# Reordering of the q and k projections and the router logits in the TensorE program of a fused attention and MoE kernel

A Trainium2 kernel in raw Bass, reviewed for correctness before it was run.

## The reference

~~~python
import numpy as np
import jax
import jax.numpy as jnp
def _softmax(x, axis=-1):
    return jax.nn.softmax(x, axis=axis)
def _gelu(x):
    return jax.nn.gelu(x, approximate=True)
def _silu(x):
    return jax.nn.silu(x)
def _sigmoid(x):
    return jax.nn.sigmoid(x)
def _layernorm(x, axis=-1, eps=1e-05):
    m = jnp.mean(x, axis=axis, keepdims=True)
    v = jnp.var(x, axis=axis, keepdims=True)
    return (x - m) / jnp.sqrt(v + eps)
def _scatter_add(tgt, idx, src, axis=0):
    return tgt.at[idx].add(src)
def _segment_sum(src, seg, n):
    return jax.ops.segment_sum(src, seg, n)
kernel_name = 'mk_seq_preln_d1_jaxref_r8_e61fa3'
def setup_inputs(seed: int=0):
    np.random.seed(seed)
    _w = jnp.asarray
    def _L0_attn_setup():
        import jax, jax.numpy as jnp
        import numpy as np
        EPS = 1e-06
        CHUNK = 128
        def _feature_map(x):
            return jax.nn.elu(x) + 1.0
        def _linear_attention(q, k, v):
            B, T, D = q.shape
            C = CHUNK
            N = T // C
            qc = q.reshape(B, N, C, D).transpose(1, 0, 2, 3)
            kc = k.reshape(B, N, C, D).transpose(1, 0, 2, 3)
            vc = v.reshape(B, N, C, D).transpose(1, 0, 2, 3)
            mask = jnp.tril(jnp.ones((C, C), bool))
            def step(carry, inp):
                key_sum, kv_sum = carry
                qi, ki, vi = inp
                A = jnp.einsum('bcd,bsd->bcs', qi, ki)
                A = jnp.where(mask, A, 0.0)
                num = jnp.einsum('bcs,bse->bce', A, vi) + jnp.einsum('bcd,bde->bce', qi, kv_sum)
                den = A.sum(-1) + jnp.einsum('bcd,bd->bc', qi, key_sum) + EPS
                out_i = num / den[..., None]
                key_sum = key_sum + ki.sum(1)
                kv_sum = kv_sum + jnp.einsum('bcd,bce->bde', ki, vi)
                return ((key_sum, kv_sum), out_i)
            init = (jnp.zeros((B, D), q.dtype), jnp.zeros((B, D, D), q.dtype))
            (key_sum, kv_sum), out = jax.lax.scan(step, init, (qc, kc, vc))
            out = out.transpose(1, 0, 2, 3).reshape(B, T, D)
            return (out, key_sum, kv_sum)
        def _reference_tuple_inner(chunk, Wq, bq, Wk, bk, Wv, bv, Wo, bo):
            q = _feature_map(chunk @ Wq.T + bq)
            k = _feature_map(chunk @ Wk.T + bk)
            v = chunk @ Wv.T + bv
            attn, key_sum, kv_sum = _linear_attention(q, k, v)
            out = attn @ Wo.T + bo
            return (out, key_sum, kv_sum)
        key = jax.random.key(seed)
        ks = jax.random.split(key, 9)
        B, T, D = (4, 256, 128)
        s = 1.0 / np.sqrt(D)
        f32 = jnp.float32
        return {'chunk': jax.random.normal(ks[0], (B, T, D), f32), 'Wq': jax.random.normal(ks[1], (D, D), f32) * s, 'bq': jnp.zeros((D,), f32), 'Wk': jax.random.normal(ks[2], (D, D), f32) * s, 'bk': jnp.zeros((D,), f32), 'Wv': jax.random.normal(ks[3], (D, D), f32) * s, 'bv': jnp.zeros((D,), f32), 'Wo': jax.random.normal(ks[4], (D, D), f32) * s, 'bo': jnp.zeros((D,), f32)}
    _L0_attn_in = _L0_attn_setup()
    def _L0_ffn_setup():
        import jax, jax.numpy as jnp
        import numpy as np
        E = 8
        TOP_K = 2
        ROUTE_SCALE = 1.0
        ALPHA = 1.702
        LIMIT = 7.0
        D = 128
        F = 128
        B, S = (2, 128)
        def swiglu(h):
            g = jnp.minimum(h[..., ::2], LIMIT)
            l = jnp.clip(h[..., 1::2], -LIMIT, LIMIT)
            return g * jax.nn.sigmoid(ALPHA * g) * (l + 1.0)
        if __name__ == '__main__':
            out = reference(**setup_inputs())
            print(out.shape, out.dtype)
        key = jax.random.key(seed)
        ks = jax.random.split(key, 16)
        sd = 1.0 / np.sqrt(D)
        sf = 1.0 / np.sqrt(F)
        return {'x': jax.random.normal(ks[0], (B, S, D), jnp.float32), 'gate_w': jax.random.normal(ks[1], (E, D), jnp.float32) * sd, 'gate_b': jax.random.normal(ks[2], (E,), jnp.float32) * 0.01, 'w1': jax.random.normal(ks[3], (E, 2 * F, D), jnp.float32) * sd, 'b1': jax.random.normal(ks[4], (E, 2 * F), jnp.float32) * 0.01, 'w3': jax.random.normal(ks[5], (E, 2 * F, D), jnp.float32) * sd, 'b3': jax.random.normal(ks[6], (E, 2 * F), jnp.float32) * 0.01, 'w2': jax.random.normal(ks[7], (E, D, F), jnp.float32) * sf, 'b2': jax.random.normal(ks[8], (E, D), jnp.float32) * 0.01, 'sw1': jax.random.normal(ks[9], (2 * F, D), jnp.float32) * sd, 'sb1': jax.random.normal(ks[10], (2 * F,), jnp.float32) * 0.01, 'sw3': jax.random.normal(ks[11], (2 * F, D), jnp.float32) * sd, 'sb3': jax.random.normal(ks[12], (2 * F,), jnp.float32) * 0.01, 'sw2': jax.random.normal(ks[13], (D, F), jnp.float32) * sf, 'sb2': jax.random.normal(ks[14], (D,), jnp.float32) * 0.01}
    _L0_ffn_in = _L0_ffn_setup()
    _d = {'L0_attn_chunk': _L0_attn_in['chunk'], 'L0_attn_Wq': _L0_attn_in['Wq'], 'L0_attn_bq': _L0_attn_in['bq'], 'L0_attn_Wk': _L0_attn_in['Wk'], 'L0_attn_bk': _L0_attn_in['bk'], 'L0_attn_Wv': _L0_attn_in['Wv'], 'L0_attn_bv': _L0_attn_in['bv'], 'L0_attn_Wo': _L0_attn_in['Wo'], 'L0_attn_bo': _L0_attn_in['bo'], 'L0_ffn_gate_w': _L0_ffn_in['gate_w'], 'L0_ffn_gate_b': _L0_ffn_in['gate_b'], 'L0_ffn_w1': _L0_ffn_in['w1'], 'L0_ffn_b1': _L0_ffn_in['b1'], 'L0_ffn_w3': _L0_ffn_in['w3'], 'L0_ffn_b3': _L0_ffn_in['b3'], 'L0_ffn_w2': _L0_ffn_in['w2'], 'L0_ffn_b2': _L0_ffn_in['b2'], 'L0_ffn_sw1': _L0_ffn_in['sw1'], 'L0_ffn_sb1': _L0_ffn_in['sb1'], 'L0_ffn_sw3': _L0_ffn_in['sw3'], 'L0_ffn_sb3': _L0_ffn_in['sb3'], 'L0_ffn_sw2': _L0_ffn_in['sw2'], 'L0_ffn_sb2': _L0_ffn_in['sb2']}
    _x0 = _d['L0_attn_chunk']
    _d['L0_attn_chunk'] = jax.random.normal(jax.random.fold_in(jax.random.key(seed), 1), (16, 512, 128), dtype=_x0.dtype)
    del _x0
    return _d
def reference(L0_attn_chunk, L0_attn_Wq, L0_attn_bq, L0_attn_Wk, L0_attn_bk, L0_attn_Wv, L0_attn_bv, L0_attn_Wo, L0_attn_bo, L0_ffn_gate_w, L0_ffn_gate_b, L0_ffn_w1, L0_ffn_b1, L0_ffn_w3, L0_ffn_b3, L0_ffn_w2, L0_ffn_b2, L0_ffn_sw1, L0_ffn_sb1, L0_ffn_sw3, L0_ffn_sb3, L0_ffn_sw2, L0_ffn_sb2):
    def _L0_attn_ref(chunk, Wq, bq, Wk, bk, Wv, bv, Wo, bo):
        import jax, jax.numpy as jnp
        import numpy as np
        EPS = 1e-06
        CHUNK = 128
        def _feature_map(x):
            return jax.nn.elu(x) + 1.0
        def _linear_attention(q, k, v):
            B, T, D = q.shape
            C = CHUNK
            N = T // C
            qc = q.reshape(B, N, C, D).transpose(1, 0, 2, 3)
            kc = k.reshape(B, N, C, D).transpose(1, 0, 2, 3)
            vc = v.reshape(B, N, C, D).transpose(1, 0, 2, 3)
            mask = jnp.tril(jnp.ones((C, C), bool))
            def step(carry, inp):
                key_sum, kv_sum = carry
                qi, ki, vi = inp
                A = jnp.einsum('bcd,bsd->bcs', qi, ki)
                A = jnp.where(mask, A, 0.0)
                num = jnp.einsum('bcs,bse->bce', A, vi) + jnp.einsum('bcd,bde->bce', qi, kv_sum)
                den = A.sum(-1) + jnp.einsum('bcd,bd->bc', qi, key_sum) + EPS
                out_i = num / den[..., None]
                key_sum = key_sum + ki.sum(1)
                kv_sum = kv_sum + jnp.einsum('bcd,bce->bde', ki, vi)
                return ((key_sum, kv_sum), out_i)
            init = (jnp.zeros((B, D), q.dtype), jnp.zeros((B, D, D), q.dtype))
            (key_sum, kv_sum), out = jax.lax.scan(step, init, (qc, kc, vc))
            out = out.transpose(1, 0, 2, 3).reshape(B, T, D)
            return (out, key_sum, kv_sum)
        def _reference_tuple_inner(chunk, Wq, bq, Wk, bk, Wv, bv, Wo, bo):
            q = _feature_map(chunk @ Wq.T + bq)
            k = _feature_map(chunk @ Wk.T + bk)
            v = chunk @ Wv.T + bv
            attn, key_sum, kv_sum = _linear_attention(q, k, v)
            out = attn @ Wo.T + bo
            return (out, key_sum, kv_sum)
        return _reference_tuple_inner(chunk, Wq, bq, Wk, bk, Wv, bv, Wo, bo)[0]
    def _L0_ffn_ref(x, gate_w, gate_b, w1, b1, w3, b3, w2, b2, sw1, sb1, sw3, sb3, sw2, sb2):
        import jax, jax.numpy as jnp
        import numpy as np
        E = 8
        TOP_K = 2
        ROUTE_SCALE = 1.0
        ALPHA = 1.702
        LIMIT = 7.0
        D = 128
        F = 128
        B, S = (2, 128)
        def swiglu(h):
            g = jnp.minimum(h[..., ::2], LIMIT)
            l = jnp.clip(h[..., 1::2], -LIMIT, LIMIT)
            return g * jax.nn.sigmoid(ALPHA * g) * (l + 1.0)
        if __name__ == '__main__':
            out = reference(**setup_inputs())
            print(out.shape, out.dtype)
        inp_shape = x.shape
        xt = x.reshape(-1, D)
        logits = xt @ gate_w.T
        scores = jax.nn.softmax(logits.astype(jnp.float32), axis=-1)
        biased = scores + gate_b.astype(jnp.float32)
        idx = jax.lax.top_k(biased, TOP_K)[1]
        weights = (jnp.take_along_axis(scores, idx, axis=-1) * ROUTE_SCALE).astype(x.dtype)
        cw = jnp.sum(jax.nn.one_hot(idx, E, dtype=x.dtype) * weights[..., None], axis=1)
        h1 = jnp.einsum('td,efd->etf', xt, w1) + b1[:, None, :]
        h3 = jnp.einsum('td,efd->etf', xt, w3) + b3[:, None, :]
        a = swiglu(h1 * h3)
        y = jnp.einsum('etf,edf->etd', a, w2) + b2[:, None, :]
        routed = jnp.einsum('te,etd->td', cw, y)
        sh = swiglu((xt @ sw1.T + sb1) * (xt @ sw3.T + sb3))
        shared = sh @ sw2.T + sb2
        return (routed + shared).reshape(inp_shape)
    x = L0_attn_chunk
    x = x + _L0_attn_ref(_layernorm(x, axis=-1), L0_attn_Wq, L0_attn_bq, L0_attn_Wk, L0_attn_bk, L0_attn_Wv, L0_attn_bv, L0_attn_Wo, L0_attn_bo)
    x = x + _L0_ffn_ref(_layernorm(x, axis=-1), L0_ffn_gate_w, L0_ffn_gate_b, L0_ffn_w1, L0_ffn_b1, L0_ffn_w3, L0_ffn_b3, L0_ffn_w2, L0_ffn_b2, L0_ffn_sw1, L0_ffn_sb1, L0_ffn_sw3, L0_ffn_sb3, L0_ffn_sw2, L0_ffn_sb2)
    return x
_drawn_inputs = setup_inputs
def setup_inputs(seed=0):
    import zlib
    import numpy as np
    out = dict(_drawn_inputs(seed))
    spreads = {'L0_attn_bq': (0.0, 0.8),
     'L0_attn_bk': (0.0, 0.8),
     'L0_attn_bv': (0.0, 0.1),
     'L0_attn_bo': (0.0, 0.1)}
    factors = {'L0_attn_Wq': 4.611,
     'L0_attn_Wk': 3.299,
     'L0_ffn_b1': 8.0,
     'L0_ffn_b3': 8.0,
     'L0_ffn_b2': 8.0,
     'L0_ffn_sb1': 6.854,
     'L0_ffn_sb3': 7.427,
     'L0_ffn_sb2': 8.0}
    for name, (base, spread) in spreads.items():
        noise = np.random.default_rng([zlib.crc32(name.encode()), seed]).standard_normal(out[name].shape)
        drawn = base * np.exp(spread * noise) if base else spread * noise
        out[name] = jnp.asarray(drawn.astype(out[name].dtype))
    for name, factor in factors.items():
        out[name] = (out[name] * factor).astype(out[name].dtype)
    return out
~~~

## The kernel before

This version passed the check below.

~~~python
from contextlib import ExitStack
import concourse.bass as bass
from concourse import mybir
F32 = mybir.dt.float32
F32R = mybir.dt.float32r
ACT = mybir.ActivationFunctionType
ALU = mybir.AluOpType
AX_X = mybir.AxisListType.X
P = 128
D = 128
TOK = 512
CH = TOK // P
NR = 8
NE = NR + 1
LIMIT = 7.0
LN_EPS = 1e-5
DEN_EPS = 1e-6
ROUTE_STEPS = 7
LN_STEPS = 4
E_EXP = 6
C_BUP, C_BQ, C_BK, C_BV, C_SB2, N_COL = 0, 4 * NE, 4 * NE + 1, 4 * NE + 2, 4 * NE + 3, 4 * NE + 4
def block_kernel(nc, x_in, w_up, w_down, attn_w, cols, rows, gate_w, b2rows, out):
    NB = x_in.shape[0] // TOK
    x_b = x_in.rearrange("(b c p) d -> b p c d", c=CH, p=P)
    out_b = out.rearrange("(b c p) d -> b p c d", c=CH, p=P)
    cw_dram = nc.dram_tensor("cw_dram", [2, NR, TOK], F32, kind="Internal").ap()
    with ExitStack() as ctx:
        def sb(name, shape, dt=F32):
            return ctx.enter_context(nc.sbuf_tensor(name, shape, dt))
        def bank(name):
            return ctx.enter_context(nc.psum_tensor(name, [P, TOK], F32))
        def sem(name):
            return ctx.enter_context(nc.semaphore(name))
        up_f32 = sb("up_f32", [P, NE, 4, P])
        down_f32 = sb("down_f32", [P, NE, D])
        up_hi, up_lo = sb("up_hi", [P, NE, 4, P], F32R), sb("up_lo", [P, NE, 4, P], F32R)
        down_hi, down_lo = sb("down_hi", [P, NE, D], F32R), sb("down_lo", [P, NE, D], F32R)
        attn_sb = sb("attn_sb", [P, 4, P])
        wov = sb("wov", [P, D])
        bvo = sb("bvo", [P, D])
        bv_wide = sb("bv_wide", [P, P])
        col = sb("col", [P, N_COL])
        row = sb("row", [P, D + NR])
        gate_f32 = sb("gate_f32", [P, NR])
        gate_split = sb("gate_split", [P, 2, NR], F32R)
        b2_sb = sb("b2_sb", [NR, D])
        ident = sb("ident", [P, P])
        causal = sb("causal", [P, P])
        earlier = sb("earlier", [P, NR, NR])
        minus_half = sb("minus_half", [P, CH])
        x_sb = [sb(f"x_sb{i}", [P, CH, D]) for i in range(2)]
        stats1, mv1 = sb("stats1", [P, CH, 6]), sb("mv1", [P, 6, CH])
        stats2, mv2 = sb("stats2", [P, CH, 6]), sb("mv2", [P, 6, CH])
        var1, rstd1, shift1 = sb("var1", [P, CH]), sb("rstd1", [P, CH]), sb("shift1", [P, CH])
        var2, rstd2, shift2 = sb("var2", [P, CH]), sb("rstd2", [P, CH]), sb("shift2", [P, CH])
        xn = sb("xn", [P, CH, D])
        xnT = sb("xnT", [P, TOK])
        q_exp, q_relu, qf = sb("q_exp", [P, TOK]), sb("q_relu", [P, TOK]), sb("qf", [P, TOK])
        k_exp, k_relu, kf = sb("k_exp", [P, TOK]), sb("k_relu", [P, TOK]), sb("kf", [P, TOK])
        v1 = sb("v1", [P, CH, D + 1])
        a_diag = sb("a_diag", [P, CH, P])
        a_off = sb("a_off", [P, 6, P])
        x_bo = sb("x_bo", [P, CH, D])
        den, rden = sb("den", [P, CH]), sb("rden", [P, CH])
        y_sb = [sb(f"y_sb{i}", [P, CH, D]) for i in range(4)]
        yn = sb("yn", [P, CH, D])
        ynT_hi = [sb(f"ynT_hi{i}", [P, TOK], F32R) for i in range(2)]
        ynT_lo = [sb(f"ynT_lo{i}", [P, TOK], F32R) for i in range(2)]
        r_log = sb("r_log", [P, CH, NR])
        r_max, r_lg, r_ex = sb("r_max", [P, CH]), sb("r_lg", [P, CH, NR]), sb("r_ex", [P, CH, NR])
        r_sum, r_inv, r_sc = sb("r_sum", [P, CH]), sb("r_inv", [P, CH]), sb("r_sc", [P, CH, NR])
        r_b = sb("r_b", [P, CH, NR])
        r_gt, r_eq = sb("r_gt", [P, CH, NR, NR]), sb("r_eq", [P, CH, NR, NR])
        r_tie, r_before = sb("r_tie", [P, CH, NR, NR]), sb("r_before", [P, CH, NR, NR])
        r_place = sb("r_place", [P, CH, NR])
        r_cw = sb("r_cw", [P, CH, NR])
        cwT = [sb(f"cwT{i}", [NR, TOK]) for i in range(2)]
        cw_wide = sb("cw_wide", [P, NR, TOK])
        h3_sb = [[sb(f"h3_sb{i}{h}", [P, TOK]) for h in "gl"] for i in range(2)]
        gate_act = [sb(f"gate_act{i}", [P, TOK]) for i in range(2)]
        lin = [sb(f"lin{i}", [P, TOK]) for i in range(2)]
        glu = [sb(f"glu{i}", [P, TOK]) for i in range(2)]
        glu_w = [sb(f"glu_w{i}", [P, TOK]) for i in range(2)]
        act = [sb(f"act{i}", [P, TOK]) for i in range(2)]
        act_hi = [sb(f"act_hi{i}", [P, TOK], F32R) for i in range(2)]
        act_lo = [sb(f"act_lo{i}", [P, TOK], F32R) for i in range(2)]
        ffT = sb("ffT", [P, TOK])
        o_sb = [sb(f"o_sb{i}", [P, CH, D]) for i in range(2)]
        h_bank = [bank(f"h_bank{k}") for k in range(4)]
        ff_bank = bank("ff_bank")
        misc_bank = bank("misc_bank")
        at_bank = [bank(f"at_bank{k}") for k in range(2)]
        w_loaded = [sem(f"w_loaded{e}") for e in range(NE)]
        c_loaded, aw_loaded = sem("c_loaded"), sem("aw_loaded")
        x_loaded = [sem("x_loaded0"), sem("x_loaded1")]
        o_stored = [sem("o_stored0"), sem("o_stored1")]
        pool_const, dve_const = sem("pool_const"), sem("dve_const")
        w_hi_done, w_lo_done = sem("w_hi_done"), sem("w_lo_done")
        wov_mm, wov_ready = sem("wov_mm"), sem("wov_ready")
        ln1_step, ln2_step, route_step, den_step = (sem("ln1_step"), sem("ln2_step"),
                                                    sem("route_step"), sem("den_step"))
        rstd1_done, rstd2_done = sem("rstd1_done"), sem("rstd2_done")
        xn_ready, t1_done, xnT_ready = sem("xn_ready"), sem("t1_done"), sem("xnT_ready")
        q_mm, k_mm, v_mm = sem("q_mm"), sem("k_mm"), sem("v_mm")
        q_read, k_read = sem("q_read"), sem("k_read")
        qk_ready, v_ready = sem("qk_ready"), sem("v_ready")
        diag_mm, off_mm, off2_mm = sem("diag_mm"), sem("off_mm"), sem("off2_mm")
        diag_ready, off_ready, off2_ready = sem("diag_ready"), sem("off_ready"), sem("off2_ready")
        xbo_ready, num_mm, y_ready = sem("xbo_ready"), sem("num_mm"), sem("y_ready")
        yn_ready, t2_done = sem("yn_ready"), sem("t2_done")
        ynT_hi_ready, ynT_lo_ready = sem("ynT_hi_ready"), sem("ynT_lo_ready")
        gate_mm, lg_ready, ex_ready = sem("gate_mm"), sem("lg_ready"), sem("ex_ready")
        biased_ready, compared = sem("biased_ready"), sem("compared")
        order_step, before_ready = sem("order_step"), sem("before_ready")
        cw_ready, cwT_mm, cwT_ready = sem("cw_ready"), sem("cwT_mm"), sem("cwT_ready")
        h_ready, h3_copied, h_used = sem("h_ready"), sem("h3_copied"), sem("h_used")
        ga_ready, lin_ready, glu_ready = sem("ga_ready"), sem("lin_ready"), sem("glu_ready")
        cw_written, gluw_ready = sem("cw_written"), sem("gluw_ready")
        cw_loaded = [sem(f"cw_loaded{e}") for e in range(NR)]
        act_ready, act_hi_ready, act_lo_ready = sem("act_ready"), sem("act_hi_ready"), sem("act_lo_ready")
        down_done, ff_copied = sem("down_done"), sem("ff_copied")
        ffo_mm, o_ready = sem("ffo_mm"), sem("o_ready")
        OFF = [(0, 1), (0, 2), (0, 3), (2, 3), (1, 2), (1, 3)]
        def walk(eng, body):
            body(-2, 2, -1, False, False, False, True)
            body(-1, 3, -1, False, False, True, True)
            body(0, 0, 0, True, False, True, True)
            with eng.Fori(0, (NB - 4) // 4) as i:
                for j in range(1, 5):
                    body(4 * i + j, j % 4, 2 * i + j // 2, True, True, True, True)
            body(NB - 3, 1, (NB - 3) // 2, True, True, True, True)
            body(NB - 2, 2, (NB - 2) // 2, True, True, True, False)
            body(NB - 1, 3, (NB - 1) // 2, True, True, False, False)
            body(NB, 0, NB // 2, False, True, False, False)
        ROUTE_AT = {(6, 2): 0, (6, 3): 1, (6, 4): 4, (7, 4): 2, (8, 1): 3}
        block = ctx.enter_context(nc.Block())
        @block.sync
        def _(sp):
            sp.dma_start(x_sb[0][:], x_b[0]).then_inc(x_loaded[0], 16)
            sp.dma_start(col[:], cols).then_inc(c_loaded, 16)
            sp.dma_start(attn_sb[:], attn_w).then_inc(aw_loaded, 16)
            sp.dma_start(row[:], rows).then_inc(c_loaded, 16)
            sp.dma_start(gate_f32[:], gate_w).then_inc(c_loaded, 16)
            sp.dma_start(b2_sb[:], b2rows).then_inc(c_loaded, 16)
            sp.dma_start(x_sb[1][:], x_b[1]).then_inc(x_loaded[1], 16)
            for e in range(NE):
                sp.dma_start(up_f32[:, e], w_up[:, e]).then_inc(w_loaded[e], 16)
                sp.dma_start(down_f32[:, e], w_down[:, e]).then_inc(w_loaded[e], 16)
            def body(n, q, h, ff, old, late, early):
                par = q % 2
                if ff:
                    sp.wait_ge(cwT_ready, n + 1)
                    sp.dma_start(cw_dram[par], cwT[par][:]).then_inc(cw_written, 16)
                    sp.wait_ge(cw_written, 16 * n + 16)
                    for e in range(NR):
                        if not (isinstance(n, int) and n == 0):
                            sp.wait_ge(gluw_ready, NR * n - NR + e + 1)
                        sp.dma_start(cw_wide[:, e], cw_dram[par, e:e + 1].broadcast_to([P, TOK])).then_inc(cw_loaded[e], 16)
                if early and not (isinstance(n, int) and (n < -1 or n + 3 >= NB)):
                    sp.wait_ge(xbo_ready, n + 2)
                    sp.wait_ge(xn_ready, n + 2)
                    sp.dma_start(x_sb[1 - par][:], x_b[n + 3]).then_inc(x_loaded[1 - par], 16)
                if old:
                    sp.wait_ge(o_ready, n)
                    sp.dma_start(out_b[n - 1], o_sb[1 - par][:]).then_inc(o_stored[1 - par], 16)
            walk(sp, body)
            for i in range(2):
                sp.wait_ge(o_stored[i], 16 * (NB // 2))
        @block.scalar
        def _(act_e):
            def split_hi(e):
                act_e.wait_ge(w_loaded[e], 32)
                act_e.activation(up_hi[:, e], up_f32[:, e], ACT.Copy).then_inc(w_hi_done, 1)
                act_e.activation(down_hi[:, e], down_f32[:, e], ACT.Copy).then_inc(w_hi_done, 1)
            def normalize(dst, src, rstd, shift, ready):
                for c in range(CH):
                    i = act_e.activation(dst[:, c], src[:, c], ACT.Identity, bias=shift[:, c:c + 1],
                                         scale=rstd[:, c:c + 1])
                i.then_inc(ready, 1)
            act_e.wait_ge(wov_mm, 1)
            act_e.activation(wov[:], at_bank[1][:, 0:D], ACT.Copy).then_inc(wov_ready, 1)
            act_e.activation(bvo[:], at_bank[1][:, D:2 * D], ACT.Copy).then_inc(wov_ready, 1)
            def body(n, q, h, ff, old, late, early):
                par = q % 2
                m = n + 1
                for e in range(NE):
                    u, r = 9 * n + e, (par + e) % 2
                    if ff:
                        act_e.wait_ge(h_ready, 4 * u + 1)
                        act_e.activation(h3_sb[r][0][:], h_bank[0][:], ACT.Identity,
                                         bias=col[:, 4 * e:4 * e + 1]).then_inc(h3_copied, 1)
                    if early and e == 8:
                        act_e.wait_ge(off_mm, m + 2)
                        if late:
                            act_e.wait_ge(num_mm, 2 * m + 2)
                        act_e.activation(a_off[:, 0:4], at_bank[1][:].rearrange("p (k t) -> p k t", t=P),
                                         ACT.Copy).then_inc(off_ready, 1)
                    if late and e == 0:
                        act_e.wait_ge(off2_mm, m + 1)
                        act_e.activation(a_off[:, 4:6], at_bank[0][:, 0:2 * P].rearrange("p (k t) -> p k t", t=P),
                                         ACT.Copy).then_inc(off2_ready, 1)
                    if late and e == 4:
                        act_e.wait_ge(t2_done, m + 1)
                        act_e.activation(ynT_hi[1 - par][:], at_bank[1][:], ACT.Copy).then_inc(ynT_hi_ready, 1)
                    if late and e == 3:
                        act_e.wait_ge(rstd2_done, 2 * m + 2)
                        if not (isinstance(m, int) and m < 1):
                            act_e.wait_ge(t2_done, m)
                        normalize(yn, y_sb[(q + 1) % 4], rstd2, shift2, yn_ready)
                    if early and e == 3:
                        act_e.wait_ge(t1_done, m + 2)
                        if late:
                            act_e.wait_ge(v_mm, m + 1)
                        act_e.activation(xnT[:], at_bank[0][:], ACT.Copy).then_inc(xnT_ready, 1)
                    if ff:
                        act_e.wait_ge(h_ready, 4 * u + 3)
                        act_e.activation(h3_sb[r][1][:], h_bank[2][:], ACT.Identity,
                                         bias=col[:, 4 * e + 2:4 * e + 3]).then_inc(h3_copied, 1)
                    if late and e == 6:
                        act_e.wait_ge(lg_ready, m + 1)
                        act_e.activation(r_ex[:], r_lg[:], ACT.Exp).then_inc(ex_ready, 1)
                    if early and e == 6:
                        act_e.activation(q_exp[:], at_bank[1][:], ACT.Exp,
                                         bias=col[:, C_BQ:C_BQ + 1]).then_inc(q_read, 1)
                        act_e.activation(k_exp[:], at_bank[0][:], ACT.Exp,
                                         bias=col[:, C_BK:C_BK + 1]).then_inc(k_read, 1)
                    if ff and e == 0:
                        act_e.wait_ge(cwT_mm, n + 1)
                        act_e.activation(cwT[par][:], misc_bank[0:NR, :], ACT.Copy).then_inc(cwT_ready, 1)
                    if ff and e > 0 and e != E_EXP or old and e == 0:
                        act_e.wait_ge(act_ready, u)
                        if not (isinstance(u, int) and u < 3):
                            act_e.wait_ge(down_done, u - 2)
                        act_e.activation(act_hi[1 - r][:], act[1 - r][:], ACT.Copy).then_inc(act_hi_ready, 1)
                    if ff:
                        act_e.wait_ge(ga_ready, u + 1)
                        act_e.activation(glu[r][:], gate_act[r][:],
                                         ACT.Gelu_apprx_sigmoid).then_inc(glu_ready, 1)
                    if old and e == 1:
                        act_e.wait_ge(down_done, NE * n)
                        act_e.activation(ffT[:], ff_bank[:], ACT.Identity,
                                         bias=col[:, C_SB2:C_SB2 + 1]).then_inc(ff_copied, 1)
                    if early and e == 0:
                        act_e.wait_ge(rstd1_done, 2 * m + 4)
                        if late:
                            act_e.wait_ge(t1_done, m + 1)
                        normalize(xn, x_sb[par], rstd1, shift1, xn_ready)
                    if early and e == 5:
                        act_e.wait_ge(k_mm, m + 2)
                        if late:
                            act_e.wait_ge(qk_ready, 2 * m + 2)
                        act_e.activation(q_relu[:], at_bank[1][:], ACT.Relu,
                                         bias=col[:, C_BQ:C_BQ + 1]).then_inc(q_read, 1)
                        act_e.activation(k_relu[:], at_bank[0][:], ACT.Relu,
                                         bias=col[:, C_BK:C_BK + 1]).then_inc(k_read, 1)
                    if isinstance(n, int) and n == -1:
                        split_hi(e)
            walk(act_e, body)
        @block.vector
        def _(dve):
            def chunk_bc(small):
                return small.unsqueeze(2).to_broadcast([P, CH, NR])
            def norm_stats(src, stats, mv, var, step, m, used):
                for c in range(CH):
                    i = dve.bn_stats(stats[:, c], src[:, c])
                i.then_inc(step, 1)
                if not (isinstance(m, int) and m < 1):
                    dve.wait_ge(used, 2 * m)
                dve.wait_ge(step, LN_STEPS * m + 1)
                dve.tensor_tensor(mv[:, 0], stats[:, :, 1], stats[:, :, 4], ALU.add)
                dve.tensor_tensor(mv[:, 1], stats[:, :, 1], stats[:, :, 4], ALU.subtract)
                dve.tensor_tensor(mv[:, 2], stats[:, :, 2], stats[:, :, 5], ALU.add).then_inc(step, 1)
                dve.wait_ge(step, LN_STEPS * m + 2)
                dve.tensor_scalar(mv[:, 3], mv[:, 0], -0.5, None, ALU.mult)
                dve.tensor_scalar(mv[:, 5], mv[:, 2], 1.0 / D, LN_EPS, ALU.mult, ALU.add)
                dve.scalar_tensor_tensor(mv[:, 4], mv[:, 1], 0.25, mv[:, 1], ALU.mult, ALU.mult).then_inc(step, 1)
                dve.wait_ge(step, LN_STEPS * m + 3)
                dve.tensor_tensor(var[:], mv[:, 4], mv[:, 5], ALU.add).then_inc(step, 1)
            def routing_scores(m):
                dve.wait_ge(gate_mm, m + 1)
                lg = misc_bank[:, 0:2 * CH * NR].rearrange("p (c k r) -> p c k r", k=2, r=NR)
                dve.tensor_copy(r_lg[:], lg[:, :, 1]).then_inc(route_step, 1)
                dve.wait_ge(route_step, ROUTE_STEPS * m + 1)
                dve.tensor_tensor(r_log[:], lg[:, :, 0], r_lg[:], ALU.add).then_inc(route_step, 1)
                dve.wait_ge(route_step, ROUTE_STEPS * m + 2)
                dve.reduce_max(r_max[:], r_log[:], AX_X).then_inc(route_step, 1)
                dve.wait_ge(route_step, ROUTE_STEPS * m + 3)
                dve.tensor_tensor(r_lg[:], r_log[:], chunk_bc(r_max[:]), ALU.subtract).then_inc(lg_ready, 1)
            def routing_choice(m, piece):
                def after(i):
                    dve.wait_ge(route_step, ROUTE_STEPS * m + i)
                if piece == 0:
                    dve.wait_ge(ex_ready, m + 1)
                    dve.reduce_sum(r_sum[:], r_ex[:], AX_X).then_inc(route_step, 1)
                    after(4)
                    dve.reciprocal(r_inv[:], r_sum[:]).then_inc(route_step, 1)
                if piece == 1:
                    after(5)
                    dve.tensor_tensor(r_sc[:], r_ex[:], chunk_bc(r_inv[:]), ALU.mult).then_inc(route_step, 1)
                    after(6)
                    dve.tensor_tensor(r_b[:], r_sc[:], row[:, D:D + NR].unsqueeze(1).to_broadcast([P, CH, NR]),
                                      ALU.add).then_inc(biased_ready, 1)
                if piece == 4:
                    mine = r_b[:].unsqueeze(3).to_broadcast([P, CH, NR, NR])
                    other = r_b[:].unsqueeze(2).to_broadcast([P, CH, NR, NR])
                    dve.wait_ge(biased_ready, m + 1)
                    dve.tensor_tensor(r_gt[:], other, mine, ALU.is_gt)
                    dve.tensor_tensor(r_eq[:], other, mine, ALU.is_equal).then_inc(compared, 1)
                if piece == 2:
                    dve.wait_ge(before_ready, m + 1)
                    dve.reduce_sum(r_place[:], r_before[:], AX_X).then_inc(route_step, 1)
                if piece == 3:
                    after(7)
                    dve.scalar_tensor_tensor(r_cw[:], r_place[:], 2.0, r_sc[:], ALU.is_lt, ALU.mult).then_inc(cw_ready, 1)
            def body(n, q, h, ff, old, late, early):
                par = q % 2
                m = n + 1
                ahead = not (isinstance(n, int) and n + 3 >= NB)
                y = y_sb[(q + 1) % 4]
                for e in range(NE):
                    u, r = 9 * n + e, (par + e) % 2
                    def routing(place):
                        if late and (e, place) in ROUTE_AT:
                            routing_choice(m, ROUTE_AT[e, place])
                    if early and e == 8:
                        dve.wait_ge(diag_mm, m + 2)
                        if late:
                            dve.wait_ge(num_mm, 2 * m + 2)
                        dve.tensor_tensor(a_diag[:], at_bank[0][:].rearrange("p (c t) -> p c t", t=P),
                                          causal[:].unsqueeze(1).to_broadcast([P, CH, P]), ALU.mult).then_inc(diag_ready, 1)
                    if old and e == 3:
                        dve.wait_ge(ffo_mm, n)
                        if not (isinstance(n, int) and n < 3):
                            dve.wait_ge(o_stored[1 - par], 16 * (h - (1 if par == 0 else 0)))
                        dve.tensor_tensor(o_sb[1 - par][:], misc_bank[:].rearrange("p (c d) -> p c d", d=D),
                                          y_sb[(q + 3) % 4][:], ALU.add).then_inc(o_ready, 1)
                    if late and e == 1:
                        o = [at_bank[1 - g][:, 0:2 * (D + 1)].rearrange("p (c d) -> p c d", d=D + 1) for g in range(2)]
                        for g in range(2):
                            dve.wait_ge(num_mm, 2 * m + g + 1)
                            i = dve.tensor_scalar(den[:, 2 * g:2 * g + 2], o[g][:, :, D], DEN_EPS, None, ALU.add)
                        i.then_inc(den_step, 1)
                        dve.wait_ge(den_step, 2 * m + 1)
                        dve.reciprocal(rden[:], den[:]).then_inc(den_step, 1)
                        dve.wait_ge(den_step, 2 * m + 2)
                        dve.wait_ge(xbo_ready, m + 1)
                        for c in range(CH):
                            i = dve.scalar_tensor_tensor(y[:, c], o[c // 2][:, c % 2, 0:D], rden[:, c:c + 1], x_bo[:, c],
                                                         ALU.mult, ALU.add)
                        i.then_inc(y_ready, 1)
                    if late and e == 5:
                        routing_scores(m)
                    if ahead and e == 5:
                        dve.wait_ge(x_loaded[1 - par], 16 * (h + 2 + par))
                        norm_stats(x_sb[1 - par], stats1, mv1, var1, ln1_step, m + 2, rstd1_done)
                    if early and e == 6:
                        dve.wait_ge(v_mm, m + 2)
                        if late:
                            dve.wait_ge(num_mm, 2 * m + 2)
                        dve.tensor_tensor(v1[:, :, 0:D], misc_bank[:].rearrange("p (c d) -> p c d", d=D),
                                          bvo[:].unsqueeze(1).to_broadcast([P, CH, D]), ALU.add).then_inc(v_ready, 1)
                    if ff:
                        dve.wait_ge(h3_copied, 2 * u + 1)
                        dve.wait_ge(h_ready, 4 * u + 2)
                        dve.scalar_tensor_tensor(gate_act[r][:], h_bank[1][:], col[:, 4 * e + 1:4 * e + 2],
                                                 h3_sb[r][0][:], ALU.add, ALU.mult).then_inc(h_used, 1)
                    routing(0)
                    if late and e == 4:
                        dve.wait_ge(t2_done, m + 1)
                        dve.wait_ge(ynT_hi_ready, m + 1)
                        dve.tensor_tensor(ynT_lo[1 - par][:], at_bank[1][:], ynT_hi[1 - par][:].bitcast(F32),
                                          ALU.subtract).then_inc(ynT_lo_ready, 1)
                    if ff and e > 0 or old and e == 0:
                        dve.wait_ge(lin_ready, u)
                        if e == 1:
                            dve.wait_ge(glu_ready, u)
                            if not (isinstance(u, int) and u < 3):
                                dve.wait_ge(act_lo_ready, u - 2)
                            src = glu
                        else:
                            dve.wait_ge(gluw_ready, NR * n + (e - 1 if e else 0))
                            src = glu_w
                        dve.scalar_tensor_tensor(act[1 - r][:], lin[1 - r][:], 1.0, src[1 - r][:],
                                                 ALU.add, ALU.mult).then_inc(act_ready, 1)
                    if ff and e == E_EXP:
                        dve.wait_ge(act_ready, u)
                        dve.wait_ge(act_hi_ready, u - 1)
                        if not (isinstance(u, int) and u < 3):
                            dve.wait_ge(down_done, u - 2)
                        dve.tensor_copy(act_hi[1 - r][:], act[1 - r][:]).then_inc(act_hi_ready, 1)
                    routing(1)
                    if ff:
                        dve.wait_ge(h_used, 2 * u + 1)
                        dve.tensor_scalar(gate_act[r][:], gate_act[r][:], LIMIT, None, ALU.min).then_inc(ga_ready, 1)
                    routing(2)
                    if ff:
                        dve.wait_ge(h3_copied, 2 * u + 2)
                        dve.wait_ge(h_ready, 4 * u + 4)
                        dve.scalar_tensor_tensor(lin[r][:], h_bank[3][:], col[:, 4 * e + 3:4 * e + 4],
                                                 h3_sb[r][1][:], ALU.add, ALU.mult).then_inc(h_used, 1)
                    if early and e == 6:
                        dve.wait_ge(q_read, 2 * m + 4)
                        if late:
                            dve.wait_ge(off2_mm, m + 1)
                        dve.scalar_tensor_tensor(qf[:], q_exp[:], 1.0, q_relu[:], ALU.min, ALU.add).then_inc(qk_ready, 1)
                        dve.wait_ge(k_read, 2 * m + 4)
                        dve.scalar_tensor_tensor(kf[:], k_exp[:], 1.0, k_relu[:], ALU.min, ALU.add).then_inc(qk_ready, 1)
                    routing(3)
                    if late and e == 1:
                        dve.wait_ge(y_ready, m + 1)
                        norm_stats(y, stats2, mv2, var2, ln2_step, m, rstd2_done)
                    if ff:
                        dve.wait_ge(h_used, 2 * u + 2)
                        dve.tensor_scalar(lin[r][:], lin[r][:], LIMIT, -LIMIT, ALU.min, ALU.max).then_inc(lin_ready, 1)
                    routing(4)
            dve.wait_ge(x_loaded[0], 16)
            norm_stats(x_sb[0], stats1, mv1, var1, ln1_step, 0, rstd1_done)
            dve.wait_ge(c_loaded, 64)
            dve.tensor_copy(bv_wide[:], col[:, C_BV:C_BV + 1].to_broadcast([P, P])).then_inc(dve_const, 1)
            dve.tensor_copy(gate_split[:, 0], gate_f32[:]).then_inc(dve_const, 1)
            dve.wait_ge(dve_const, 2)
            dve.tensor_tensor(gate_split[:, 1], gate_f32[:], gate_split[:, 0].bitcast(F32), ALU.subtract).then_inc(dve_const, 1)
            dve.wait_ge(pool_const, 8)
            walk(dve, body)
        @block.gpsimd
        def _(pool):
            def ones_where_zero(t, base, pattern, chan, count):
                pool.wait_ge(pool_const, count)
                pool.affine_select(out=t, in_=t, compare_op=ALU.not_equal, fill=1.0, base=base,
                                   pattern=pattern, channel_multiplier=chan).then_inc(pool_const, 1)
            pool.memset(minus_half[:], -0.5).then_inc(pool_const, 1)
            pool.memset(ident[:], 0.0).then_inc(pool_const, 1)
            pool.memset(causal[:], 1.0).then_inc(pool_const, 1)
            pool.memset(v1[:], 1.0).then_inc(pool_const, 1)
            ones_where_zero(ident[:], 0, [[-1, P]], 1, 2)
            pool.memset(earlier[:], 1.0).then_inc(pool_const, 1)
            pool.wait_ge(pool_const, 3)
            pool.affine_select(out=causal[:], in_=causal[:], compare_op=ALU.is_ge, fill=0.0, base=0,
                               pattern=[[1, P]], channel_multiplier=-1).then_inc(pool_const, 1)
            pool.wait_ge(pool_const, 6)
            pool.affine_select(out=earlier[:], in_=earlier[:], compare_op=ALU.is_ge, fill=0.0, base=-1,
                               pattern=[[1, NR], [-1, NR]], channel_multiplier=0).then_inc(pool_const, 1)
            def rsqrt(var, mv, rstd, shift, step, m, done, used):
                pool.wait_ge(step, LN_STEPS * (m + 1))
                if not (isinstance(m, int) and m < 1):
                    pool.wait_ge(used, m)
                pool.tensor_tensor(rstd[:], var[:], minus_half[:], ALU.pow).then_inc(done, 1)
                pool.wait_ge(done, 2 * m + 1)
                pool.tensor_tensor(shift[:], mv[:, 3], rstd[:], ALU.mult).then_inc(done, 1)
            def body(n, q, h, ff, old, late, early):
                par = q % 2
                ahead = not (isinstance(n, int) and n + 3 >= NB)
                m = n + 1
                for e in range(NE):
                    u, r = 9 * n + e, (par + e) % 2
                    if late and e == 2:
                        rsqrt(var2, mv2, rstd2, shift2, ln2_step, m, rstd2_done, yn_ready)
                    if isinstance(n, int) and n == -2 and e == 0:
                        rsqrt(var1, mv1, rstd1, shift1, ln1_step, 0, rstd1_done, xn_ready)
                    if ahead and e == 6:
                        rsqrt(var1, mv1, rstd1, shift1, ln1_step, m + 2, rstd1_done, xn_ready)
                    lone = isinstance(n, int) and n == NB - 1
                    if lone and e >= 2:
                        pool.wait_ge(glu_ready, u + 1)
                        pool.wait_ge(cw_loaded[e - 1], 16 * n + 16)
                        pool.tensor_tensor(glu_w[r][:], glu[r][:], cw_wide[:, e - 1], ALU.mult).then_inc(gluw_ready, 1)
                    if ff and e > 0 or old and e == 0:
                        pool.wait_ge(act_hi_ready, u)
                        pool.tensor_tensor(act_lo[1 - r][:], act[1 - r][:], act_hi[1 - r][:].bitcast(F32),
                                           ALU.subtract).then_inc(act_lo_ready, 1)
                    if ff and e >= 1 and not (lone and e >= 2):
                        pool.wait_ge(glu_ready, u + 1)
                        pool.wait_ge(cw_loaded[e - 1], 16 * n + 16)
                        pool.tensor_tensor(glu_w[r][:], glu[r][:], cw_wide[:, e - 1], ALU.mult).then_inc(gluw_ready, 1)
                    if early and e == 8:
                        if isinstance(n, int) and n == -2:
                            pool.wait_ge(c_loaded, 64)
                        if late:
                            pool.wait_ge(y_ready, m + 1)
                        pool.tensor_tensor(x_bo[:], x_sb[par][:], row[:, 0:D].unsqueeze(1).to_broadcast([P, CH, D]),
                                           ALU.add).then_inc(xbo_ready, 1)
                    if late and e == 6:
                        pool.wait_ge(compared, m + 1)
                        for c in range(CH):
                            i = pool.tensor_tensor(r_tie[:, c], r_eq[:, c], earlier[:], ALU.mult)
                        i.then_inc(order_step, 1)
                        pool.wait_ge(order_step, m + 1)
                        pool.tensor_tensor(r_before[:], r_gt[:], r_tie[:], ALU.add).then_inc(before_ready, 1)
                    if isinstance(n, int) and n == -1:
                        pool.wait_ge(w_hi_done, 2 * e + 2)
                        pool.tensor_tensor(up_lo[:, e], up_f32[:, e], up_hi[:, e].bitcast(F32), ALU.subtract).then_inc(w_lo_done, 1)
                        pool.tensor_tensor(down_lo[:, e], down_f32[:, e], down_hi[:, e].bitcast(F32), ALU.subtract).then_inc(w_lo_done, 1)
            walk(pool, body)
        @block.tensor
        def _(pe):
            def three(out_ap, w_hi, w_lo, x_hi, x_lo, start=True, stop=True):
                pe.matmul(out_ap, w_hi, x_hi, start=start, stop=False)
                pe.matmul(out_ap, w_hi, x_lo, start=False, stop=False)
                return pe.matmul(out_ap, w_lo, x_hi, start=False, stop=stop)
            def transposes(dst, src):
                for c in range(CH):
                    i = pe.transpose(dst[:, c * P:(c + 1) * P], src(c), ident[:])
                return i
            pe.wait_ge(aw_loaded, 16)
            pe.wait_ge(dve_const, 1)
            pe.matmul(at_bank[1][:, 0:D], attn_sb[:, 2], attn_sb[:, 3], start=True, stop=True)
            pe.matmul(at_bank[1][:, D:2 * D], bv_wide[:], attn_sb[:, 3], start=True, stop=True).then_inc(wov_mm, 1)
            def scores(dst, s, t):
                return pe.matmul(dst, kf[:, s * P:(s + 1) * P], qf[:, t * P:(t + 1) * P], start=True, stop=True)
            pe.wait_ge(pool_const, 5)
            def up(n, par, e):
                u = 9 * n + e
                if e == 0:
                    pe.wait_ge(ynT_hi_ready, n + 1)
                    pe.wait_ge(ynT_lo_ready, n + 1)
                if isinstance(n, int) and n == 0:
                    pe.wait_ge(w_lo_done, 2 * e + 2)
                for k in range(4):
                    if not (isinstance(u, int) and u == 0):
                        pe.wait_ge(h_used if k % 2 else h3_copied, 2 * u - 1 + k // 2)
                    three(h_bank[k][:], up_hi[:, e, k], up_lo[:, e, k], ynT_hi[par][:],
                          ynT_lo[par][:]).then_inc(h_ready, 1)
            def down(n, par, e):
                pe.wait_ge(act_lo_ready, 9 * n + e + 1)
                if e == 0:
                    if not (isinstance(n, int) and n == 0):
                        pe.wait_ge(ff_copied, n)
                    pe.wait_ge(cwT_ready, n + 1)
                    pe.matmul(ff_bank[:], b2_sb[:], cwT[par][:], start=True, stop=False)
                r = (par + e) % 2
                three(ff_bank[:], down_hi[:, e], down_lo[:, e], act_hi[r][:], act_lo[r][:],
                      start=False, stop=(e == NE - 1)).then_inc(down_done, 1)
            def batch_rows(n):
                pe.wait_ge(ff_copied, n)
                transposes(misc_bank, lambda c: ffT[:, c * P:(c + 1) * P]).then_inc(ffo_mm, 1)
            def logits(n, par):
                pe.wait_ge(ynT_lo_ready, n + 2)
                if isinstance(n, int) and n == -1:
                    pe.wait_ge(dve_const, 3)
                elif not (isinstance(n, int) and n == 0):
                    pe.wait_ge(o_ready, n)
                for c in range(CH):
                    t = slice(c * P, (c + 1) * P)
                    dst = misc_bank[:, 2 * NR * c:2 * NR * (c + 1)]
                    pe.matmul(dst, ynT_hi[1 - par][:, t], gate_split[:].rearrange("p k r -> p (k r)"), start=True, stop=False)
                    i = pe.matmul(dst[:, 0:NR], ynT_lo[1 - par][:, t], gate_split[:, 0], start=False, stop=True)
                i.then_inc(gate_mm, 1)
            def body(n, q, h, ff, old, late, early):
                par = q % 2
                m = n + 1
                for e in range(NE):
                    if ff and not (isinstance(n, int) and n == 0 and e == 0):
                        up(n, par, e)
                    if ff and e == 0:
                        pe.wait_ge(cw_ready, n + 1)
                        if not (isinstance(n, int) and n + 1 >= NB):
                            pe.wait_ge(v_ready, n + 2)
                        for c in range(CH):
                            i = pe.transpose(misc_bank[0:NR, c * P:(c + 1) * P], r_cw[:, c], ident[:])
                        i.then_inc(cwT_mm, 1)
                    if ff and e >= 2:
                        down(n, par, e - 2)
                    if old and e < 2:
                        down(n - 1, 1 - par, NE - 2 + e)
                    if late and e == 0:
                        pe.wait_ge(v_ready, m + 1)
                        pe.wait_ge(off_ready, m + 1)
                        pe.wait_ge(off2_ready, m + 1)
                        for c in range(CH):
                            dst = at_bank[1 - c // 2][:, (c % 2) * (D + 1):(c % 2 + 1) * (D + 1)]
                            for s in range(c + 1):
                                w = a_diag[:, c] if s == c else a_off[:, OFF.index((s, c))]
                                i = pe.matmul(dst, w, v1[:, s], start=(s == 0), stop=(s == c))
                            if c % 2:
                                i.then_inc(num_mm, 1)
                    if old and e == 2:
                        batch_rows(n)
                    if early and e == 2:
                        if late:
                            pe.wait_ge(y_ready, m + 1)
                        pe.wait_ge(xn_ready, m + 2)
                        transposes(at_bank[0], lambda c: xn[:, c]).then_inc(t1_done, 1)
                    if late and e == 3:
                        pe.wait_ge(yn_ready, m + 1)
                        transposes(at_bank[1], lambda c: yn[:, c]).then_inc(t2_done, 1)
                    if late and e == 4:
                        logits(n, par)
                    if early and e == 4:
                        pe.wait_ge(xnT_ready, m + 2)
                        if late:
                            pe.wait_ge(ynT_lo_ready, m + 1)
                        if isinstance(n, int) and n == -2:
                            pe.wait_ge(wov_ready, 2)
                        pe.matmul(at_bank[1][:], attn_sb[:, 0], xnT[:], start=True, stop=True).then_inc(q_mm, 1)
                        pe.matmul(at_bank[0][:], attn_sb[:, 1], xnT[:], start=True, stop=True).then_inc(k_mm, 1)
                    if early and e == 5:
                        if late:
                            pe.wait_ge(lg_ready, m + 1)
                        for c in range(CH):
                            i = pe.matmul(misc_bank[:, c * D:(c + 1) * D], xnT[:, c * P:(c + 1) * P], wov[:],
                                          start=True, stop=True)
                        i.then_inc(v_mm, 1)
                    if isinstance(n, int) and n == -1 and e == 5:
                        up(0, 0, 0)
                    if early and e == 7:
                        pe.wait_ge(qk_ready, 2 * m + 4)
                        for c in range(CH):
                            i = scores(at_bank[0][:, c * P:(c + 1) * P], c, c)
                        i.then_inc(diag_mm, 1)
                        pe.wait_ge(k_read, 2 * m + 4)
                        for k in range(4):
                            i = scores(at_bank[1][:, k * P:(k + 1) * P], *OFF[k])
                        i.then_inc(off_mm, 1)
                    if early and e == 8:
                        pe.wait_ge(diag_ready, m + 2)
                        for k in range(2):
                            i = scores(at_bank[0][:, k * P:(k + 1) * P], *OFF[4 + k])
                        i.then_inc(off2_mm, 1)
            walk(pe, body)
def kernel(**inputs):
    import numpy as _np
    import concourse.bacc as _bacc
    from concourse import mybir as _mybir
    from concourse.bass_utils import run_bass_kernel_spmd as _run
    a = {k: _np.asarray(v) for k, v in inputs.items()}
    ffn, attn = "L0_ffn_", "L0_attn_"
    x = a[attn + "chunk"]
    def up(name):
        w = _np.concatenate([a[ffn + "s" + name][None], a[ffn + name]])
        return w.reshape(w.shape[0], -1, 2, w.shape[2]).transpose(3, 0, 2, 1)
    def up_bias(name):
        b = _np.concatenate([a[ffn + "s" + name][None], a[ffn + name]])
        return b.reshape(b.shape[0], -1, 2).transpose(1, 0, 2)
    w_up = _np.stack([up("w3"), up("w1")], axis=3).reshape(128, 9, 4, 128)
    b_up = _np.stack([up_bias("b3"), up_bias("b1")], axis=3).reshape(128, 36)
    w_down = _np.concatenate([a[ffn + "sw2"][None], a[ffn + "w2"]]).transpose(2, 0, 1)
    attn_w = _np.stack([a[attn + "Wq"].T, a[attn + "Wk"].T, a[attn + "Wv"], a[attn + "Wo"].T], axis=1)
    cols = _np.concatenate([b_up] + [a[k][:, None] for k in (attn + "bq", attn + "bk", attn + "bv", ffn + "sb2")], axis=1)
    rows = _np.broadcast_to(_np.concatenate([a[attn + "bo"], a[ffn + "gate_b"]])[None], (128, 136))
    arrays = {
        "in_x": x.reshape(-1, x.shape[-1]), "in_w_up": w_up, "in_w_down": w_down, "in_attn_w": attn_w,
        "in_cols": cols, "in_rows": rows, "in_gate_w": a[ffn + "gate_w"].T,
        "in_b2rows": a[ffn + "b2"],
    }
    arrays = {k: _np.ascontiguousarray(v) for k, v in arrays.items()}
    nc = _bacc.Bacc("TRN2", target_bir_lowering=False, num_devices=1)
    args = [nc.dram_tensor(k, v.shape, _mybir.dt.from_np(v.dtype), kind="ExternalInput").ap()
            for k, v in arrays.items()]
    args.append(nc.dram_tensor("out", arrays["in_x"].shape, _mybir.dt.float32, kind="ExternalOutput").ap())
    block_kernel(nc, *args)
    r = _run(nc, [arrays], core_ids=[0])
    return r.results[0]["out"].reshape(x.shape)
~~~

## The change

In step 4 of each batch body, TensorE now issues the k projection as soon as `xnT` is ready, because its bank `at_bank[0]` does not depend on the split of `ynT`. The q projection follows once `ynT_lo_ready` shows that `at_bank[1]` is free, and the router logits come last. The aim is to fill TensorE's wait on the VectorE subtraction with the k matmul and to start the attention projections ahead of the logits.

~~~diff
--- before.py
+++ after.py
@@ -582,18 +582,19 @@
                         transposes(at_bank[0], lambda c: xn[:, c]).then_inc(t1_done, 1)
                     if late and e == 3:
                         pe.wait_ge(yn_ready, m + 1)
                         transposes(at_bank[1], lambda c: yn[:, c]).then_inc(t2_done, 1)
+                    if early and e == 4:
+                        pe.wait_ge(xnT_ready, m + 2)
+                        if isinstance(n, int) and n == -2:
+                            pe.wait_ge(wov_ready, 2)
+                        pe.matmul(at_bank[0][:], attn_sb[:, 1], xnT[:], start=True, stop=True).then_inc(k_mm, 1)
+                    if early and e == 4:
+                        if late:
+                            pe.wait_ge(ynT_lo_ready, m + 1)
+                        pe.matmul(at_bank[1][:], attn_sb[:, 0], xnT[:], start=True, stop=True).then_inc(q_mm, 1)
                     if late and e == 4:
                         logits(n, par)
-                    if early and e == 4:
-                        pe.wait_ge(xnT_ready, m + 2)
-                        if late:
-                            pe.wait_ge(ynT_lo_ready, m + 1)
-                        if isinstance(n, int) and n == -2:
-                            pe.wait_ge(wov_ready, 2)
-                        pe.matmul(at_bank[1][:], attn_sb[:, 0], xnT[:], start=True, stop=True).then_inc(q_mm, 1)
-                        pe.matmul(at_bank[0][:], attn_sb[:, 1], xnT[:], start=True, stop=True).then_inc(k_mm, 1)
                     if early and e == 5:
                         if late:
                             pe.wait_ge(lg_ready, m + 1)
                         for c in range(CH):
~~~

## The check

The check is the build for the chip, then a run in the instruction-level simulator with its race detector on. The run must end, and the outputs must be finite and agree with the reference within bounds. The ways it can end:

A. it passes
B. a data race: two accesses to the same memory (SBUF, PSUM or DRAM) that nothing orders, a PSUM bank conflict among them
C. a semaphore race: a wait that different increments can meet, or an increment or clear that is not ordered with a wait and can change what the wait sees
D. deadlock or hang: instructions wait on each other for ever, whether the build finds the cycle, the simulator stops, or the run times out
E. NaN or inf turns up in an output or on the way
F. wrong values: finite, but they differ from the reference by more than the check allows
G. a read of memory that was never written or still holds another tile's data, or an access out of bounds
H. the build refuses the kernel: no space, an operand or instruction that the hardware rules do not allow, or a check of the builder such as low-precision accumulation
I. the chip stops the program with an error

## The review, before the run

**What moved.** The old PE order at e == 4 was logits, q into `at_bank[1]`, k into `at_bank[0]`. The new order is k, the wait on `ynT_lo_ready`, q, logits. The semaphore counts are unchanged: one `k_mm`, one `q_mm` and one `gate_mm` per trip. What each increment proves about earlier PE work has changed.

**`at_bank[0]` (k), safe.** The previous occupant is the xn transpose, read by ACT into `xnT`. The wait `pe.wait_ge(xnT_ready, m + 2)` still precedes the k matmul. The older occupants (numerators, `a_off[:, 4:6]`) were cleared before the e == 2 transposes through `y_ready`. ACT reads k after `k_mm`, which the k matmul itself increments.

**`at_bank[1]`, writer side, safe.** The q matmul still waits for `ynT_lo_ready`, and VectorE waits for `ynT_hi_ready` before that subtraction. Both readers of the yn transpose are therefore done. On the first trip `wov_ready >= 2` is waited before k, and so before q.

**`at_bank[1]`, reader side, the doubtful place.** ACT at e == 5 does `act_e.wait_ge(k_mm, m + 2)` and then `act_e.activation(q_relu[:], at_bank[1][:], ACT.Relu, ...)`. No engine waits on `q_mm`. In the old order `k_mm` covered q as well, because q was issued first and, by the Trainium skill's page "TensorE: Matmul & The Clock Gate", matmuls complete in program order. Now `k_mm` fires before q is done, so something else must order q ahead of this read.

- Trips with ff (n >= 0): earlier in its e == 5 step ACT waits `h_ready >= 4u + 1` with u = 9n + 5. PE makes that increment in `up(n, par, 5)`, issued after the e == 4 q matmul. The steady state is covered by accident.
- n = -2 (m = -1, ff and late False): ACT has no `h_ready` wait, and the `qk_ready` wait is skipped. Its only waits on this trip up to the `q_relu` read are `rstd1_done >= 2`, `t1_done >= 1` and `k_mm >= 1`. PE raises `k_mm` to 1 on the k matmul, and the q matmul comes next. Nothing orders the q write before the `q_relu` read of `at_bank[1]`. If ACT reads early, columns 0 to 255 hold the wov/bvo products and columns 256 to 511 were never written.
- n = -1 (m = 0, ff False): ACT waits `k_mm >= 2` and `qk_ready >= 2`, and the latter belongs to the preceding trip. PE's q matmul waits `ynT_lo_ready >= 1` after k, which widens the gap. The latest ACT wait touching this bank is `t2_done >= 1`, which precedes q. The read may take the transposed yn. `up(0, 0, 0)` runs at e == 5, but ACT first waits on `h_ready` at n = 0.

So two prologue trips have a PE write and an ACT read of the same bank, on all partitions, with no happens-before edge. The "PSUM — Partial Sum Buffer" page also makes a concurrent access of this kind a bank collision. The `q_exp` read at e == 6 has the same missing order on n = -2; on n = -1 it sits after `lg_ready >= 1`, which follows the later logits.

**Logits, safe.** `misc_bank` is still guarded by `o_ready`, and the v matmul by `lg_ready`. `ynT_lo_ready` is waited again inside `logits`. ACT's `xnT` copy does not depend on the logits, so placing them after q and k closes no cycle.

**Later users of `at_bank[1]`.** The off-diagonal scores wait `k_read >= 2m + 4`. ACT issues its q reads before the final k read, so that direction holds.

**Shapes, dtypes and space.** Operands are identical and no tile or semaphore was added. The arithmetic is unchanged once the order holds.

**Least trust.** The e == 5 `q_relu` read of `at_bank[1]` on n = -2, where the first conflict arises. Stale or NaN values could follow, but the race detector should object at the conflicting access.

Chances: A 3%, B 90%, C 1%, D 1%, E 2%, F 1%, G 2%, H 0%, I 0%.

Forecast: B.

## The result

The version read memory that it had not written, or went out of bounds.

~~~text
RuntimeError: Attempt to read data for psum tensor at_bank1 (id: 8) accessed memory that's partially uninitialized
~~~

## The repair

A later version passed the same check. Against the failing version:

~~~diff
--- before.py
+++ after.py
@@ -247,6 +247,7 @@
                         normalize(xn, x_sb[par], rstd1, shift1, xn_ready)
                     if early and e == 5:
                         act_e.wait_ge(k_mm, m + 2)
+                        act_e.wait_ge(q_mm, m + 2)
                         if late:
                             act_e.wait_ge(qk_ready, 2 * m + 2)
                         act_e.activation(q_relu[:], at_bank[1][:], ACT.Relu,
~~~

## Why

**The fault.** The change reversed the two projections on TensorE. Before it, q was issued into `at_bank[1]` and then k into `at_bank[0]`, each with its own increment. After it, k comes first with `.then_inc(k_mm, 1)`, and q follows with `.then_inc(q_mm, 1)`.

The reader on ScalarE was left as it was:

`act_e.wait_ge(k_mm, m + 2)`
`act_e.activation(q_relu[:], at_bank[1][:], ACT.Relu, ...)`

No engine waited on `q_mm`. The wait on `k_mm` had covered q only because TensorE issued q before k. With the order reversed, `k_mm` says nothing about q.

**How the message comes about.** Take the first trip, n = -2, so m = -1. Before it, `at_bank[1]` has received two matmuls, into columns `0:D` and `D:2D`. With D = 128 and TOK = 512, that is columns 0 to 255 of 512.

The first-trip writers of the bank are the q matmul at e == 4 and the off-diagonal scores at e == 7. The yn transposes and the numerators need `late`, which is False. So until q is written, columns 256 to 511 have never been written.

1. TensorE finishes k and raises `k_mm` to 1.
2. ScalarE, at e == 5, has `k_mm >= 1`. `late` is False, so it skips `qk_ready`. `ff` is False, so it has no `h_ready` wait.
3. ScalarE reads all 512 columns of `at_bank[1]` for `q_relu`, before q has filled the bank.

Until q lands, half the bank is written and half is not, which is what "partially uninitialized" on `at_bank1` says. The second trip, n = -1, cannot give this message. By then the four score blocks of n = -2 have filled columns 0 to 511, and `k_read`, `off_mm` and `off_ready` order the accesses around them. A read too early there would return old data.

From n = 0 on, ScalarE's `h_ready` wait at e == 5 lies behind `up(n, par, 5)`, which TensorE issues after q. Those trips are ordered without `q_mm`.

**The repair.** It adds one line, `act_e.wait_ge(q_mm, m + 2)`. `q_mm` rises once per `early` trip: 1 on n = -2 and 2 on n = -1, which are the values m + 2 asks for. The wait stands before `q_relu`. It also covers `q_exp` at e == 6, since that comes later in ScalarE's own program.

This is a cure: it supplies the missing edge from q's completion to its reader, on both prologue trips. It closes no cycle. On n = -1, q waits for `ynT_lo_ready`, whose ScalarE part is issued at e == 4, before the new wait.

The new TensorE order was kept, so moving the logits behind q was not at fault. The `wov_ready` and `ynT_lo_ready` waits, the `misc_bank` guards and the numerics have nothing to do with it.

**Not settled.** The message does not name the instruction. `q_relu` follows from the code as the first read of the bank that can meet unwritten columns. Whether the race detector would also have reported the pair, had the read been allowed to go on, was not run. Nor is it shown whether n = -1 would in fact have read too early.

## On a chip

Yes, it could do harm: on the two prologue trips nothing orders ScalarE's read after the q matmul, so q features of the first two batches can be built from stale bank contents. The Trainium skill's page "PSUM — Partial Sum Buffer" adds that a ScalarE read overlapping a TensorE write in one bank and quadrant raises a collision error and mostly returns wrong data. The missing order rests on the code; how the timing would fall on a chip is not shown.

## The review in hindsight

The review named the cause exactly: the `q_relu` read on n = -2, `k_mm` no longer covering q, and `q_mm` waited on by nobody. It chose another letter, B at 90%, with 2% for G.

The step that went wrong is "Stale or NaN values could follow, but the race detector should object at the conflicting access." It assumed, without checking, that the conflict would be reported before the contents of the bank mattered.

The review had already worked out the deciding fact: "columns 256 to 511 were never written". When the read comes first, a check for memory that was never written can fire on that read alone. The conflicting q write is then still to come. The width of the two `wov` and `bvo` writes against the full-bank read `at_bank[1][:]`, on the first trip, pointed to an uninitialised read as the first report. On n = -1, where the bank has been filled, the same missing order could have shown as a race, but not as this message.

The check of the steady state through `h_ready` and of the other buffers was sound.

## What to carry to other kernels

When two instructions on one engine swap places, list every wait on either one's semaphore and ask which other results it stood for through program order. A semaphore that is incremented and never waited on may be a sign that another one has been covering for it. Check the prologue trips separately, since the guards that order the steady state may be switched off there. If an unordered read meets memory that has not yet been fully written, expect the uninitialised read as a possible first report, ahead of the race.
